# A change to a kernel

A Trainium2 kernel in raw Bass. Each change is traced through the code before it is run; then its result is given, and at the end why.

## The inputs

From the reference program:

~~~python
kernel_name = 'mk_decoder_preln_d1_seqx_r2_84d666'
~~~

The reference program's inputs, by name, type and shape:

~~~text
x: float32 [16, 100, 512]
ctx_1024: float32 [16, 722, 512]
L0_attn_WQ: float32 [512, 2048]
L0_attn_bQ: float32 [2048]
L0_attn_WK: float32 [512, 512]
L0_attn_bK: float32 [512]
L0_attn_WV: float32 [512, 2048]
L0_attn_bV: float32 [2048]
L0_attn_WO: float32 [512, 512]
L0_attn_bO: float32 [512]
L0_attn_sink_scalars: float32 [64]
L0_attn_v_nulls: float32 [64, 32]
L0_xattn_Wq: float32 [512, 512]
L0_xattn_bq: float32 [512]
L0_xattn_Wk: float32 [512, 512]
L0_xattn_bk: float32 [512]
L0_xattn_Wv: float32 [512, 512]
L0_xattn_bv: float32 [512]
L0_xattn_Wo: float32 [512, 512]
L0_xattn_bo: float32 [512]
L0_ffn_w_freq_real: float32 [512, 512]
L0_ffn_w_freq_imag: float32 [512, 512]
L0_ffn_bias: float32 [512]
~~~

## The kernel

This version passes the check below. Parts that the changes do not touch are left out, as marked.

~~~python
from contextlib import ExitStack
import numpy as np
import concourse.bass as bass
import concourse.mybir as mybir
F32 = mybir.dt.float32
F32R = mybir.dt.float32r
ALU = mybir.AluOpType
ACT = mybir.ActivationFunctionType
AX = mybir.AxisListType
B, T, D, KV = 16, 100, 512, 722
DH, NH, NBR = 32, 16, 4
CC = D // 128
BRANCHES = [(16, 0), (128, 16), (128, 0), (256, 144)]
LIVE = [br for br, (high, low) in enumerate(BRANCHES) if low < T]
NL = len(LIVE)
# ... lines 16 to 20 left out
REMOVED = -3.0e38
class At:
    def __init__(self, const, reg=None, factor=1):
        self.const, self.reg, self.factor = const, reg, factor
    def next(self, n=1):
        return At(self.const + n, self.reg, self.factor)
    def count(self, per, k):
        n = self.const * per + k
        return n if self.reg is None else self.reg * (self.factor * per) + n
def need(eng, sem, value):
    if not isinstance(value, int) or value > 0:
        eng.wait_ge(sem, value)
# ... lines 33 to 56 left out
FOLDS = ("pp", "mp", "pm", "mm")
EVEN, BETWEEN, ODD = slice(0, D // 2 + 1), slice(1, D // 2), slice(D // 2 + 1, D)
class Early:
    def __init__(self, nc, A, ctx):
        self.signs_in, self.w_in = (ctx.enter_context(nc.semaphore(n)) for n in ("early_signs_in", "early_w_in"))
        self.fold_in = [ctx.enter_context(nc.semaphore(f"early_fold_in{c}")) for c in range(CC)]
        with ExitStack() as below:
            sb = lambda n, s: below.enter_context(nc.sbuf_tensor("early_" + n, s, F32))
# ... lines 65 to 68 left out
    def load(self, sp):
        A = self.A
        sp.dma_start(self.signs[:, :, :, :], A["fold_signs"]).then_inc(self.signs_in, 16)
        for c in range(CC):
            rows = slice(128 * c, 128 * c + 128)
            for n in FOLDS:
                sp.dma_start(self.fold[n][:, c, :], A["W" + n][rows, :]).then_inc(self.fold_in[c], 16)
# ... lines 76 to 79 left out
def self_program(nc, A, early, x1_dram, y3_dram):
    NQ = NL * D
# ... lines 82 to 87 left out
    RING = NH * NL * T // D
    SV = 2
    with ExitStack() as ctx:
        sb = lambda n, s, d=F32: ctx.enter_context(nc.sbuf_tensor("sa_" + n, s, d))
        ps = lambda n, s: ctx.enter_context(nc.psum_tensor("sa_" + n, s, F32))
        sem = lambda n: ctx.enter_context(nc.semaphore("sa_" + n))
# ... lines 94 to 97 left out
        ident = sb("ident", [128, 128])
# ... lines 99 to 112 left out
        V = sb("V", [T + 1, NL, D])
# ... lines 114 to 121 left out
        staged = [sem(f"staged{r}") for r in range(RING)]
# ... lines 123 to 159 left out
        def spread(c, k):
            at = DH * k + c
# ... lines 162 to 178 left out
        def _(sp):
            for u, (w, cols, _, _, c, _) in enumerate(UNITS):
                if u >= RING:
                    sp.wait_ge(hi_made, u - RING + 1)
                    sp.wait_ge(lo_made, u - RING + 1)
                sp.dma_start(stage[u % RING], w[128 * c:128 * c + 128, cols]).then_inc(staged[u % RING], 16)
# ... lines 185 to 202 left out
        def _(pool):
# ... lines 204 to 209 left out
            pool.dma_start(V[T:T + 1, :, :].rearrange("p n d -> p (n d)"),
                           V[0:1, :, :].rearrange("p n d -> p (n d)")).then_inc(null_in, 16)
# ... lines 212 to 214 left out
            one = pool.to_reg(1.0)
            def body(b, cur, prev, nxt, far):
# ... lines 217 to 248 left out
                if far:
                    pool.wait_ge(var_ready, b.next(2).count(1, 1))
# ... lines 251 to 254 left out
        def _(act):
            for u, (_, _, high, _, c, to) in enumerate(UNITS):
                act.wait_ge(staged[u % RING], 16 * (u // RING + 1))
                act.activation(high[:, c, to], stage[u % RING], ACT.Copy).then_inc(hi_made, 1)
# ... lines 259 to 262 left out
            act.activation(exp0, tanh0, ACT.Exp).then_inc(sink_steps, 1)
            act.activation(es3[:, :], r3[:, :], ACT.Exp).then_inc(sink_steps, 1)
# ... lines 265 to 270 left out
            def body(b, cur, prev, nxt, far):
                bn = b.next()
                def value(br):
                    act.wait_ge(v_mm, b.count(NL, br + 1))
                    act.activation(V[0:T, br, :], pp[0:T, v_bank(br), :], ACT.Copy).then_inc(v_ready, 1)
                if cur:
                    need(act, num_mm, b.count(HK, 0))
# ... lines 278 to 281 left out
                if prev:
                    need(act, y_mm, b.count(1, -1))
                    for n in range(NL):
                        act.wait_ge(rb_mm, b.count(HK * NL, HK * (n + 1 - NL)))
                        act.activation(rb[:, n, :], rb_bank[n], ACT.Copy).then_inc(rb_ready, 1)
                for g in range(QC // 4):
                    if cur and g == 1:
                        value(2)
                    if cur:
                        act.wait_ge(hT_mm, b.count(QC // 4, g + 1))
                        act.activation(qkTh[:, 4 * g:4 * g + 4, :], heads(pp[:, hT_bank(g), 0:4 * T], 4),
                                       ACT.Copy).then_inc(hT_hi, 1)
                    if nxt and g == 1:
                        act.wait_ge(xT_mm, bn.count(1, 1))
                        act.activation(xTh[:, :, :], heads(pt[:, 0:CC * T], CC), ACT.Copy).then_inc(xT_hi, 1)
                for g in range(QB + 1):
                    if cur and g < NH // 4:
                        for h in range(4 * g, 4 * g + 4):
                            act.wait_ge(s_mm, b.count(NH, h + 1))
                            act.activation(E[0:T, h, :, :], heads(pq[0:T, h % 4, 0:NL * T], NL), ACT.Exp).then_inc(e_ready, 1)
                    if nxt and g:
                        n = g - 1
                        if n == 0:
                            need(act, hT_mm, bn.count(QC // 4, 0))
# ... lines 306 to 309 left out
        def _(dve):
            for u, (_, _, high, low, c, to) in enumerate(UNITS):
                dve.wait_ge(hi_made, u + 1)
                dve.tensor_tensor(low[:, c, to], stage[u % RING], high[:, c, to].bitcast(F32),
# ... lines 314 to 317 left out
            dve.tensor_tensor(V[0:1, :, :].rearrange("p n d -> p (n d)"), rq[0:1, 0:NQ], qk[0:1, D:D + NQ],
# ... lines 319 to 334 left out
            cos3, sin3 = (t[:, :].unsqueeze(1).broadcast_to((T, NH, half)) for t in (cos, sin))
            ta, tb = (heads(tmp[:, NH * half * n:NH * half * (n + 1)], NH) for n in range(2))
            def body(b, cur, prev, nxt, far):
                bn = b.next()
                def rope(n):
# ... lines 340 to 343 left out
                    then(dve.tensor_tensor(q, q, ss[:, NH * n:NH * n + NH].unsqueeze(2).broadcast_to((T, NH, DH)), ALU.mult))
# ... lines 345 to 353 left out
                def statistics():
                    dve.wait_ge(x_in, b.next(2).count(16, 16))
                    row_stats(dve, order, xin[:, :], stats[:, :], mv[:, :], var_ready)
                def normalised():
                    need(dve, xT_mm, b.count(1, 2))
                    dve.wait_ge(rstd_ready, b.next(2).count(1, 1))
# ... lines 360 to 400 left out
                if prev:
                    need(dve, x1_out, b.count(16, -16))
# ... lines 403 to 408 left out
                if nxt:
                    at = bn.const if bn.reg is None else bn.reg + bn.const
                    dve.tensor_reduce(xsum[:, :, bass.ds(at, 1)], xT[:, :, :], AX.X, ALU.add).then_inc(sum_ready, 1)
# ... lines 412 to 424 left out
                if cur and not nxt:
                    each = lambda t: t[:, :].unsqueeze(2).broadcast_to((128, CC, B))
# ... lines 427 to 442 left out
        def _(pe):
# ... lines 444 to 453 left out
            def body(b, cur, prev, nxt, far):
                bn = b.next()
                def turn(g):
# ... lines 457 to 459 left out
                    elif g == 2:
# ... lines 461 to 463 left out
                    for i in range(4):
                        last = pe.transpose(pp[:, hT_bank(g), T * i:T * i + T],
                                            rq[:, 128 * (4 * g + i):128 * (4 * g + i) + 128], ident[0:T, 0:T])
                    last.then_inc(hT_mm, 1)
                if prev:
# ... lines 469 to 472 left out
                    for n in range(NL):
                        for g in range(CC):
                            for k in range(HK):
                                rows = slice(DH * k, DH * k + DH)
# ... lines 477 to 485 left out
                if nxt:
                    pe.wait_ge(xn_ready, bn.count(1, 1))
                    need(pe, rb_ready, b.count(NL, 0))
                    for c in range(CC):
                        last = pe.transpose(pt[:, T * c:T * c + T], xn[:, 128 * c:128 * c + 128], ident[0:T, 0:T])
# ... lines 491 to 508 left out
                for n in range(QB):
                    if cur:
                        for h in range(4 * n, 4 * n + 4):
                            if h < 4:
                                need(pe, num_used, b.count(NL, 0))
                            else:
                                pe.wait_ge(e_ready, b.count(NH, h - 3))
                            rows, g = slice(DH * (h % 4), DH * (h % 4) + DH), h // 4
# ... lines 517 to 520 left out
                    if nxt:
# ... lines 522 to 525 left out
                        cols = slice(D * n, D * n + D)
                        for c in range(CC):
                            last = split3(pe, pp[0:T, qk_bank(n), :], xTh[:, c, :], xTl[:, c, :],
                                          WqkH[:, c, cols], WqkL[:, c, cols], c == 0, c == CC - 1)
                        last.then_inc(qk_mm, 1)
                if cur and not nxt:
                    pe.wait_ge(sum_ready, B)
                    pe.wait_ge(x1_ready, b.count(1, 0))
                    for o in range(CC):
                        for c in range(CC):
                            at = NQ - SV * D + 128 * o
                            last = pe.matmul(pw[:, B * o:B * o + B], Wv[:, c, at:at + 128], xsum[:, c, :],
# ... lines 538 to 545 left out
                if cur:
# ... lines 547 to 558 left out
                    for c in range(CAP):
                        g, n = divmod(c, NL)
                        for k in range(HK):
                            h = HK * g + k
                            last = pe.matmul(pq[DH * k:DH * k + DH, n, T * g:T * g + T],
                                             V[0:T + 1, n, DH * h:DH * h + DH], E[0:T + 1, h, n, :],
# ... lines 565 to 568 left out
class Tile:
    REST = 4 * T - 3 * 128
    def __init__(self, i):
        self.i = i
        self.rest = i == 12
        self.g, self.t = divmod(i, 3)
        self.rows = 4 * self.REST if self.rest else 128
        self.dims = 128 if self.rest else 2 * DH
    def blocks(self):
        if self.rest:
            return [(DH * g, slice(self.REST * g, self.REST * (g + 1)), 3 * DH, g, slice(T - self.REST, T))
                    for g in range(4)]
        out = []
        for n in range(2):
            h = self.t + n
            lo, hi = max(128 * self.t, T * h), min(128 * self.t + 128, T * h + T)
            out.append((DH * n, slice(lo - 128 * self.t, hi - 128 * self.t), DH * h, self.g, slice(lo - T * h, hi - T * h)))
        return out
def cross_program(nc, A, early, x1_dram, y3_dram, out_dram):
    NT = 13
    STEPS = [[Tile(i) for i in range(NT)][2 * s:2 * s + 2] for s in range(7)]
    TILES = [t for s in STEPS for t in s]
    KC = 6
    HALF = 3 * 128
# ... lines 593 to 599 stand in the diff
    FIRST_SLICES = sorted(SLICES, key=lambda x: x[1])
    PLAN = [([12], [13]), ([], [0, 1]), ([2], [3]), ([4, 5], [6]), ([], [7, 8, 9]), ([10], []), ([], [11])]
    FIRST_PLAN = [([8, 9, 10], [11, 12, 13]), ([], [0, 1]), ([2], [3]), ([4], []), ([], []), ([], []), ([5, 6, 7], [])]
    for plan in (PLAN, FIRST_PLAN):
        assert [n for a, b in plan[1:] + plan[:1] for n in a + b] == list(range(NSL))
    with ExitStack() as ctx:
        sb = lambda n, s, d=F32: ctx.enter_context(nc.sbuf_tensor("ca_" + n, s, d))
        ps = lambda n, s: ctx.enter_context(nc.psum_tensor("ca_" + n, s, F32))
        sem = lambda n: ctx.enter_context(nc.semaphore("ca_" + n))
        chunks = lambda t, n: t.rearrange("p (c d) -> p c d", c=n)
        KH, K32, KL, V = [None, None], [None, None], [None, None], [None, None]
        def own(p):
            KH[p] = sb(f"KH{p}", [128, CC, KV], F32R)
            with ExitStack() as below:
                K32[p] = below.enter_context(nc.sbuf_tensor(f"ca_K32{p}", [128, CC, KV], F32))
            KL[p] = sb(f"KL{p}", [128, CC, KV], F32R)
            V[p] = sb(f"V{p}", [128, KC, D])
# ... lines 617 to 619 left out
        S = [sb(f"S{r}", [128, KV]) for r in range(SLOTS)]
        W = [sb(f"W{r}", [128, KV]) for r in range(RING)]
# ... lines 622 to 626 left out
        ident = sb("ident", [128, 128])
# ... lines 628 to 631 left out
        raw = sb("raw", [128, 2, 2, HALF])
        cH, cL = sb("cH", [128, CC, HALF], F32R), sb("cL", [128, CC, HALF], F32R)
        QH, QL = sb("QH", [128, CC, 4 * T], F32R), sb("QL", [128, CC, 4 * T], F32R)
        REST = Tile.REST
# ... lines 636 to 642 stand in the diff
        stats, mv = sb("stats", [T, 6]), sb("mv", [T, 2])
        rstd, center = sb("rstd", [T, 1]), sb("center", [T, 1])
        xT, qT = sb("xT", [128, CC, T]), sb("qT", [128, CC, T])
        with ExitStack() as below:
            acc = below.enter_context(nc.psum_tensor("ca_acc", [128, 2 * CC, 512], F32))
        pS, pT = ps("pS", [128, 1024]), ps("pT", [128, 1024])
        pO, pF, pX = ps("pO", [128, 512]), ps("pF", [128, 2, 512]), ps("pX", [128, 512])
        scores = pS[:, SPLIT:SPLIT + KV]
        NUM, DEN = 0, 2 * T
        GROUPS = 5
        PARTS = 2 * (NT - 1) + 1
# ... lines 654 to 661 left out
        kv_mm, kv_out, k_hi, k_lo = sem("kv_mm"), sem("kv_out"), sem("k_hi"), sem("k_lo")
# ... lines 663 to 668 left out
        s_mm, s_ready, shift_ready, e_ready = sem("s_mm"), sem("s_ready"), sem("shift_ready"), sem("e_ready")
        peaked, removed = sem("peaked"), sem("removed")
        picked, f_ready, z_ready, rz_ready, p_ready = (sem(n) for n in ("picked", "f_ready", "z_ready", "rz_ready", "p_ready"))
        pt_mm, pt_ready, o_mm, o_kept, ot_ready = (
            sem(n) for n in ("pt_mm", "pt_ready", "o_mm", "o_kept", "ot_ready"))
        y_mm, y_kept, x2_ready, x2f_ready, f_mm, out_ready = (
            sem(n) for n in ("y_mm", "y_kept", "x2_ready", "x2f_ready", "f_mm", "out_ready"))
        SETUP = [(ident[:, :], A["ident"]), (tail_keys[:, :], A["tail_keys"]),
                 (bq[:, :], A["xbq"]), (bk[:, :], A["xbk"]), (bv[:, :], A["xbv"]),
                 (WqT[:, :, :], A["WqT"].rearrange("(c p) o -> p c o", p=128)),
                 (WoT[:, :, :], A["WoT"].rearrange("(c p) o -> p c o", p=128)),
                 (bias_o[:, :], A["xbo"][0:1, :].broadcast_to((T, D))),
                 (bias_f[:, :], A["ffn_bias"][0:1, :].broadcast_to((T, D)))]
# ... lines 682 to 693 stand in the diff
            return b.next(-1), ({0: 10, 1: 11, 2: 12, 3: 9}[t.i] if n == 4 else NT - n + t.i)
        def each_batch(eng, body):
            body(At(-1), 1, tiles=False, prev=False, nxt=True)
            body(At(0), 0, tiles=True, prev=False, nxt=True)
            for n in range(1, B - 1):
                body(At(n), n % 2, tiles=True, prev=True, nxt=True)
            body(At(B - 1), 1, tiles=True, prev=True, nxt=False)
            body(At(B), 0, tiles=False, prev=True, nxt=False)
        def batch_of(dram, b, n):
            i = b.const + n if b.reg is None else b.reg * b.factor + (b.const + n)
            return dram[bass.ds(i, 1)].rearrange("o t d -> (o t) d")
        def tiles_at(s, b, par, tiles, prev, nxt):
            nb, np_ = b.next(1), 1 - par
            pb = b.next(-1)
            cur = [(b, par, t) for t in STEPS[s]] if tiles else []
            if s:
                last = [(b, par, t) for t in STEPS[s - 1]] if tiles else []
            else:
                last = [(pb, 1 - par, t) for t in STEPS[6]] if prev else []
            if s < 6:
                coming = [(b, par, t) for t in STEPS[s + 1]] if tiles else []
            else:
                coming = [(nb, np_, t) for t in STEPS[0]] if nxt else []
            if s > 1:
# ... lines 718 to 726 stand in the diff
            return t.g if t.t == 2 else None
        def slices(s, part, b, par, tiles, nxt):
            if s == 0:
                return [(b, par, n) for n in plan_of(b)[s][part]] if tiles else []
            return [(b.next(), 1 - par, n) for n in plan_of(b.next())[s][part]] if nxt else []
        def plan_of(b):
            return PLAN if b.const else FIRST_PLAN
        def slice_of(b, n):
            return (SLICES if b.const else FIRST_SLICES)[n]
        def context_of(b, half):
            return (cH, cL) if b.const or half == 0 else (cH0, cL0)
        block = ctx.enter_context(nc.Block())
        @block.sync
        def _(sp):
            def load_context(b, half):
                k0, kn = HALVES[half]
                i = b.const + 1 if b.reg is None else b.reg * b.factor + (b.const + 1)
                for piece in range(2):
                    need(sp, ctx_hi, b.next().count(4, 2 * half + piece - 1))
                    need(sp, ctx_lo, b.next().count(4, 2 * half + piece - 1))
                    src = A["ctxT"][bass.ds(i, 1), 256 * piece:256 * piece + 256, k0:k0 + kn]
                    sp.dma_start(raw[:, piece, :, 0:kn], src.rearrange("o (c p) k -> p (o c) k", p=128)).then_inc(ctx_in[piece], 16)
            def body(b, par, tiles, prev, nxt):
# ... lines 750 to 754 left out
                if nxt:
                    need(sp, x1T_mm, b.count(1, 1))
# ... lines 757 to 771 left out
        def _(pool):
            for i in range(B):
                pool.dma_start(x1_dram[i], y3_dram[i:i + 1, :].broadcast_to((T, D)),
# ... lines 775 to 781 left out
            def key_low(bn, pn, n):
                half, _, g = slice_of(bn, n)
# ... lines 784 to 788 left out
            def context_low(bn, piece):
                kn, cs = HALVES[piece // 2][1], slice(2 * (piece % 2), 2 * (piece % 2) + 2)
                if piece % 2 == 0:
                    pool.wait_ge(kv_mm, bn.count(NSL, 7 * (piece // 2)))
# ... lines 793 to 795 left out
            def shifts(tb, tp, t):
                r, rows = ring(t, tp), slice(0, t.rows)
                pool.wait_ge(peaked, tb.count(NT, t.i + 1))
                pool.tensor_scalar(shift[rows, r:r + 1], top[r][rows, 0:1], -SCALE, None,
                                   ALU.mult).then_inc(shift_ready, 1)
            def weights(tb, tp, t):
# ... lines 802 to 811 stand in the diff
                pool.tensor_tensor(rZ[rows, k:k + 1], Z[rows, r:r + 1], minus_one[rows, :], ALU.pow).then_inc(rz_ready, 1)
            def scales(done):
                order.after(order.mark(pool.tensor_tensor(rstd[:, :], mv[:, 1:2], minus_half[:, :], ALU.pow)))
                pool.tensor_scalar(center[:, :], mv[:, 0:1], rstd[:, :], -1.0, ALU.mult, ALU.mult).then_inc(done, 1)
            def place_output(tb, tp, t):
                n = group_of(t)
                if n is None or t.rest:
                    return
                if n == 0:
                    need(pool, y_mm, tb.count(1, 0))
                pool.wait_ge(o_kept, tb.count(GROUPS, n + 1))
                pool.tensor_tensor(ctxT[:, n, :], NR[:, 0, :], NR[:, 1, :], ALU.mult).then_inc(ot_ready, 1)
            def query_low(bn):
                pool.drain()
                for h in range(4):
                    rows, cols = slice(DH * h, DH * h + DH), slice(T * h, T * h + T)
                    pool.wait_ge(q_hi, bn.count(5, h + 1))
                    need(pool, q_lo, bn.count(5, h))
                    pool.tensor_tensor(QL[rows, :, cols], qT[rows, :, :], QH[rows, :, cols].bitcast(F32),
# ... lines 831 to 833 left out
                pool.tensor_tensor(chunks(RL[3 * DH:128, :], 4)[:, :, 0:REST], qT[3 * DH:128, :, T - REST:T],
                                   chunks(RH[3 * DH:128, :], 4)[:, :, 0:REST].bitcast(F32),
                                   ALU.subtract).then_inc(q_lo, 1)
                pool.wait_ge(q_lo, bn.count(5, 5))
# ... lines 838 to 845 stand in the diff
                        inverse(*x)
                    for x in cur:
                        shifts(*x)
# ... lines 849 to 854 left out
                        pool.tensor_tensor(x2[:, :], x2[:, :], xin[:, :], ALU.add).then_inc(x2_ready, 1)
                    if s == 5 and tiles and nxt:
                        query_low(bn)
# ... lines 858 to 865 stand in the diff
                    if s in (0, 3) and tiles and nxt:
                        for piece in range(2):
                            context_low(bn, 2 * (s // 3) + piece)
# ... lines 869 to 878 left out
        def _(pe):
# ... lines 880 to 896 left out
            def project(bn, pn, n):
                half, kind, k = slice_of(bn, n)
                k0, kn = HALVES[half]
                if n % 7 == 0 or not bn.const and n == 4:
                    pe.wait_ge(ctx_lo, bn.count(4, 2 * half + 2))
                need(pe, kv_out, bn.count(NSL, n - 1))
                cH, cL = context_of(bn, half)
                for c in range(CC):
                    if kind == "K":
                        cols = slice(128 * k, 128 * k + 128)
                        last = split3(pe, pF[:, n % 2, 0:kn], WkH[:, c, cols], WkL[:, c, cols],
                                      cH[:, c, 0:kn], cL[:, c, 0:kn], c == 0, c == CC - 1)
                    else:
                        keys = slice(KEY0[k] - k0, KEY0[k] - k0 + 128)
# ... lines 911 to 913 left out
            def transposed(x, done):
                for c in range(CC):
                    last = pe.transpose(pX[:, T * c:T * c + T], x[:, 128 * c:128 * c + 128], ident[0:T, 0:T])
                last.then_inc(done, 1)
            def score(tb, tp, t):
                if t.i == 0 or t.rest:
                    pe.wait_ge(q_lo, tb.count(5, 5 if t.rest else 4))
                if t.t == 0 or t.rest:
                    pe.wait_ge(k_lo, tb.count(8, 5 + min(t.g, 3)))
                need(pe, s_ready, tb.count(NT, t.i))
                parts = [(slice(0, 512 - SPLIT), slice(SPLIT, 512)), (slice(512 - SPLIT, KV), slice(512, KV + SPLIT))]
                for keys, cols in parts:
                    out = pS[0:t.rows, cols]
                    if t.rest:
                        for g in range(4):
                            rows = slice(t.rows * g, t.rows * g + t.rows)
                            last = split3(pe, out, RH[:, rows], RL[:, rows], KH[tp][:, g, keys], KL[tp][:, g, keys],
                                          g == 0, g == 3)
                    else:
                        rows = slice(128 * t.t, 128 * t.t + 128)
                        last = split3(pe, out, QH[:, t.g, rows], QL[:, t.g, rows],
                                      KH[tp][:, t.g, keys], KL[tp][:, t.g, keys], True, True)
                last.then_inc(s_mm, 1)
            def weights_T(tb, tp, t):
                pe.wait_ge(p_ready, tb.count(NT, t.i + 1))
# ... lines 939 to 982 stand in the diff
                        pe.wait_ge(M_ready, CC)
                    if coming:
                        score(*coming[0])
                    if s == 5 and prev:
                        pe.wait_ge(x2T_ready, b.count(1, 0))
                        for c in range(CC):
                            ins = pe.matmul(pX[0:T, :], xT[:, c, :], M[:, c, :], start=c == 0, stop=c == CC - 1)
# ... lines 990 to 997 stand in the diff
                        pe.wait_ge(xn1_ready, bn.count(1, 1))
                        transposed(xin, x1T_mm)
                    if len(old) > 1:
                        weights_T(*old[1])
                    if len(coming) > 1:
                        score(*coming[1])
                    if s == 2 and tiles and not prev:
                        pe.wait_ge(q_ready, bn.count(CC, CC))
                        for c in range(CC):
                            ins = pe.matmul(pX[0:T, :], bv[:, c:c + 1].broadcast_to((128, T)), WoT[:, c, :],
                                            start=c == 0, stop=c == CC - 1)
                        ins.then_inc(bias_mm, 1)
                    if s == 2 and prev:
                        if nxt:
                            pe.wait_ge(q_ready, bn.count(CC, CC))
                        pe.wait_ge(ot_ready, b.count(GROUPS, 0))
# ... lines 1014 to 1016 left out
                    for x in slices(s, 1, b, par, tiles, nxt):
# ... lines 1018 to 1022 left out
                                ins = pe.matmul(pX[:, T * o:T * o + T], WqT[:, c, 128 * o:128 * o + 128], xT[:, c, :],
                                                start=c == 0, stop=c == CC - 1)
                        ins.then_inc(q_mm, 1)
                    if s == 4 and prev:
# ... lines 1027 to 1033 stand in the diff
            act.wait_ge(early.w_in, 16 * len(WSPLIT))
            for u, (wh, _, c) in enumerate(WSPLIT):
                act.activation(wh[:, c, :], early.staged[u][:, :], ACT.Copy).then_inc(w_hi, 1)
            for c in range(CC):
                act.wait_ge(spread_mm, c + 1)
                act.activation(spread[:, c, :], acc[:, CC + c, :], ACT.Copy).then_inc(spread_ready, 1)
# ... lines 1040 to 1042 left out
            def context_high(bn, piece):
                kn, cs = HALVES[piece // 2][1], slice(2 * (piece % 2), 2 * (piece % 2) + 2)
                if piece % 2 == 0 and bn.const:
                    act.wait_ge(kv_mm, bn.count(NSL, 7 * (piece // 2)))
                act.wait_ge(ctx_in[piece % 2], bn.count(32, 16 * (piece // 2 + 1)))
                high, _ = context_of(bn, piece // 2)
                act.activation(high[:, cs, 0:kn], raw[:, piece % 2, :, 0:kn], ACT.Copy).then_inc(ctx_hi, 1)
            def keep(bn, pn, n):
                half, kind, k = slice_of(bn, n)
                act.wait_ge(kv_mm, bn.count(NSL, n + 1))
                if kind == "V":
                    scale = tail_keys[:, 0:1] if k == KC - 1 else 1.0
                    act.activation(V[pn][:, k, :], pF[:, n % 2, :], ACT.Copy, scale=scale).then_inc(kv_out, 1)
# ... lines 1056 to 1058 left out
                act.activation(whole, pF[:, n % 2, 0:kn], ACT.Identity, bias=bk[:, k:k + 1]).then_inc(kv_out, 1)
                act.wait_ge(kv_out, bn.count(NSL, n + 1))
                act.activation(KH[pn][:, k, k0:k0 + kn], whole, ACT.Copy).then_inc(k_hi, 1)
            def exps_left(tb, tp, t):
                r, rows = ring(t, tp), slice(0, t.rows)
                ob, oi = before(tb, t, RING)
                act.wait_ge(picked, tb.count(NT, t.i + 1))
                act.wait_ge(shift_ready, tb.count(NT, t.i + 1))
                act.activation(W[r][rows, :], W[r][rows, :], ACT.Exp, bias=shift[rows, r:r + 1],
                               scale=SCALE).then_inc(f_ready, 1)
                need(act, rz_ready, ob.count(NT, oi + 1))
                act.activation(top[r][rows, :], top[r][rows, :], ACT.Exp, bias=shift[rows, r:r + 1],
                               scale=SCALE, accum_out=Z[rows, r:r + 1]).then_inc(z_ready, 1)
            def exps(tb, tp, t):
# ... lines 1073 to 1089 stand in the diff
                if n is None:
                    return
                need(act, ot_ready, tb.count(GROUPS, n))
                act.wait_ge(o_mm, parts_done(tb, t))
                src = pO[:, 0:4 * T].rearrange("p (a g q) -> p a g q", a=2, g=2)[:, :, n % 2, :]
                out = NR[:, :, :]
                if t.rest:
                    src, out = (x[3 * DH:128, :, 0:4 * REST] for x in (src, out))
                act.activation(out, src, ACT.Copy).then_inc(o_kept, 1)
# ... lines 1099 to 1107 stand in the diff
                        need(act, s_mm, b.count(NT, NT - 1 if tiles else 0))
                        act.wait_ge(q_ready, bn.count(CC, CC))
                        for h in range(4):
                            rows = slice(DH * h, DH * h + DH)
                            act.activation(QH[rows, :, T * h:T * h + T], qT[rows, :, :], ACT.Copy).then_inc(q_hi, 1)
                    if coming:
                        keep_scores(*coming[0])
                    if s == (5 if tiles else 2) and nxt:
                        need(act, s_mm, b.count(NT, NT if tiles else 0))
                        act.activation(chunks(RH[3 * DH:128, :], 4)[:, :, 0:REST], qT[3 * DH:128, :, T - REST:T],
# ... lines 1118 to 1124 stand in the diff
                        act.activation(xT[:, :, :], chunks(pX[:, 0:CC * T], CC), ACT.Copy).then_inc(x1T_ready, 1)
                    if len(old) > 1:
                        keep_weights_T(*old[1])
                    if len(coming) > 1:
                        keep_scores(*coming[1])
                    if s == 4 and prev:
                        act.wait_ge(rstd2_ready, b.count(1, 0))
                        act.activation(xin[:, :], x2[:, :], ACT.Identity, bias=center[:, 0:1],
# ... lines 1133 to 1138 left out
                    if s == 0 and nxt:
                        act.wait_ge(rstd1_ready, bn.count(1, 1))
                        act.activation(xin[:, :], xin[:, :], ACT.Identity, bias=center[:, 0:1],
                                       scale=rstd[:, 0:1]).then_inc(xn1_ready, 1)
                    if s == 0 and not tiles and nxt:
                        for c in range(CC):
                            act.wait_ge(M_mm, c + 1)
                            act.activation(M[:, c, :], acc[:, c, :], ACT.Copy, scale=1.0 / D).then_inc(M_ready, 1)
                    for x in slices(s, 1, b, par, tiles, nxt):
                        keep(*x)
                    if s == 2 and prev:
                        act.wait_ge(x1T_mm, bn.count(1, 1) if nxt else b.count(1, 1) if tiles else b.count(1, 0))
                        act.wait_ge(y_mm, b.count(1, 0))
                        act.activation(xin[:, :], pX[0:T, :], ACT.Copy).then_inc(y_kept, 1)
                    if s == 1 and nxt:
                        act.wait_ge(q_mm, bn.count(1, 1))
                        for c in range(CC):
                            act.activation(qT[:, c, :], pX[:, T * c:T * c + T], ACT.Identity,
                                           bias=bq[:, c:c + 1]).then_inc(q_ready, 1)
                    if s == 4 and prev:
                        act.wait_ge(x2T_mm, b.count(1, 1))
                        act.activation(xT[:, :, :], chunks(pX[:, 0:CC * T], CC), ACT.Copy).then_inc(x2T_ready, 1)
                    if s in (0, 3) and tiles and nxt:
                        for piece in range(2):
                            context_high(bn, 2 * (s // 3) + piece)
# ... lines 1164 to 1171 stand in the diff
            each_batch(act, body)
        @block.vector
        def _(dve):
            order = Order(dve, dve_order)
            fold, signs = early.fold, early.signs
            dve.wait_ge(early.signs_in, 16)
            for c in range(CC):
# ... lines 1179 to 1181 left out
                for f in (1, 2, 3):
                    for kind in range(2):
                        cols = ODD if kind else (EVEN if FOLDS[f] == "pm" else BETWEEN)
                        if kind in done:
                            order.after(done[kind])
                        ins = dve.scalar_tensor_tensor(
                            folded[:, c, cols], fold[FOLDS[f]][:, c, cols], signs[:, c, f, kind:kind + 1],
                            folded[:, c, cols], ALU.mult, ALU.add)
# ... lines 1190 to 1193 left out
            dve.memset(pO[:, :], 0.0).then_inc(zeroed, 1)
            for u, (wh, wl, c) in enumerate(WSPLIT):
# ... lines 1196 to 1198 left out
            def first_context_low(bn, piece):
                kn, cs = HALVES[piece // 2][1], slice(2 * (piece % 2), 2 * (piece % 2) + 2)
# ... lines 1201 to 1204 left out
            def first_query_low():
                dve.wait_ge(zeroed, 5)
                for h in range(4):
                    rows, cols = slice(DH * h, DH * h + DH), slice(T * h, T * h + T)
                    dve.wait_ge(q_hi, h + 1)
                    dve.tensor_tensor(QL[rows, :, cols], qT[rows, :, :], QH[rows, :, cols].bitcast(F32),
                                      ALU.subtract).then_inc(q_lo, 1)
                dve.wait_ge(q_hi, 5)
                dve.tensor_tensor(chunks(RL[3 * DH:128, :], 4)[:, :, 0:REST], qT[3 * DH:128, :, T - REST:T],
                                  chunks(RH[3 * DH:128, :], 4)[:, :, 0:REST].bitcast(F32),
                                  ALU.subtract).then_inc(q_lo, 1)
# ... lines 1216 to 1222 stand in the diff
                        first_context_low(bn, 1)
                    for tb, tp, t in cur:
                        r, rows = ring(t, tp), slice(0, t.rows)
# ... lines 1226 to 1232 stand in the diff
                            if k:
                                if k == 1:
                                    dve.wait_ge(removed, tb.count(NT, t.i + 1))
                                else:
                                    order.after(n_of[t.i])
                                n_of[t.i] = order.mark(dve.max(top[r][rows, 8 * k:8 * k + 8], W[r][rows, :]))
                        for tb, tp, t in cur:
                            r, rows = ring(t, tp), slice(0, t.rows)
                            eight = top[r][rows, 8 * k:8 * k + 8]
                            if k == 0:
# ... lines 1243 to 1249 stand in the diff
                            if k == TOPK // 8 - 1:
                                ins.then_inc(picked, 1)
                            else:
# ... lines 1253 to 1256 left out
                        if k == 3 and s == 1 and prev:
                            dve.wait_ge(ot_ready, b.count(GROUPS, -1))
                            dve.wait_ge(o_kept, b.count(GROUPS, 0))
                            rest = [chunks(NR[3 * DH:128, i, 0:4 * REST], 4) for i in range(2)]
                            dve.tensor_tensor(ctxT[3 * DH:128, :, T - REST:T], rest[0], rest[1],
# ... lines 1262 to 1287 left out
def kernel(**inputs):
# ... lines 1289 to 1292 left out
    cols = lambda v: np.ascontiguousarray(v.reshape(-1, 128).T)
# ... lines 1294 to 1310 left out
    arrays = {
        "cos": f32(np.cos(rope)), "sin": f32(np.sin(rope)), "ident": np.eye(128, dtype=np.float32),
# ... lines 1313 to 1319 left out
        "bV_cols": cols(a["L0_attn_bV"]), "v_nulls_cols": cols(a["L0_attn_v_nulls"]),
        "sinks_cols": cols(np.repeat(a["L0_attn_sink_scalars"], DH)),
        "WqT": swap(a["L0_xattn_Wq"]), "WkT": swap(a["L0_xattn_Wk"]),
        "WvT": swap(a["L0_xattn_Wv"]), "WoT": swap(a["L0_xattn_Wo"]),
        "xbq": cols(a["L0_xattn_bq"]), "xbk": cols(a["L0_xattn_bk"]),
        "xbv": cols(a["L0_xattn_bv"]), "xbo": row(a["L0_xattn_bo"]),
# ... lines 1326 to 1334 left out
~~~

## The check

Each version is built for the chip and then run in the instruction-level simulator with its race detector on. The run must end, and the outputs must be finite and agree with the reference within bounds. A version can fail by a data race, a semaphore race, a deadlock, NaN or inf, wrong values, a read of memory that it has not written, or a refusal by the build. The simulator fills memory that was never written with NaN and refuses most reads of bytes that still belong to an earlier tile.

## Change 1, to the kernel above

~~~diff
--- before.py
+++ after.py
@@ -593,7 +593,7 @@
     HALVES = [(0, HALF), (HALF, KV - HALF)]
     KEY0 = [128 * k for k in range(KC - 1)] + [KV - 128]
     SPLIT = 150
-    RING, SLOTS = 4, 7
+    RING, SLOTS = 4, 6
     SLICES = [(half, kind, n) for half in range(2) for kind, n in
               [("K", g) for g in range(4)] + [("V", 3 * half + k) for k in range(3)]]
     NSL = len(SLICES)
@@ -636,7 +636,7 @@
         RH, RL = (sb(n, [128, 5 * 4 * REST], F32R) for n in ("RH", "RL"))
         top = [sb(f"top{r}", [128, TOPK]) for r in range(RING)]
         shift, Z, rZ = (sb(n, [128, r]) for n, r in (("shift", RING), ("Z", RING), ("rZ", SLOTS)))
-        PT = sb("PT", [128, KC, 128])
+        PT = [sb(f"PT{n}", [128, KC, 128]) for n in range(2)]
         NR = sb("NR", [128, 2, T])
         ctxT = sb("ctxT", [128, CC, T])
         xin, x2 = (sb(n, [T, D]) for n in ("xin", "x2"))
@@ -682,12 +682,13 @@
         WSPLIT = [(WkH, WkL, c) for c in range(CC)] + [(WvH, WvL, c) for c in range(CC)]
         def ring(t, b_par):
             return (t.i + 2 * b_par) % RING
-        def slot(t):
-            return SLOTS - 1 if t.rest else 2 * (t.i // 2 % 3) + t.i % 2
+        def slot(b, t):
+            return 2 * ((len(STEPS) * b.const + t.i // 2) % 3) + t.i % 2
         def slot_before(b, t):
-            if t.rest:
-                return b.next(-1), t.i
-            return (b, t.i - 6) if t.i >= 6 else (b.next(-1), t.i + 6)
+            i = b.const * NT + t.i - 1
+            while slot(At(i // NT), TILES[i % NT]) != slot(b, t):
+                i -= 1
+            return At(i // NT), i % NT
         def before(b, t, n):
             if t.i >= n:
                 return b, t.i - n
@@ -718,9 +719,13 @@
                 old = [(b, par, t) for t in STEPS[s - 2]] if tiles else []
             else:
                 old = [(pb, 1 - par, t) for t in STEPS[5 + s]] if prev else []
-            return cur, last, old, coming
-        def parts_done(b, t, before=False):
-            return b.count(PARTS, 2 * t.i if before else min(2 * t.i + 2, PARTS))
+            if s > 2:
+                older = [(b, par, t) for t in STEPS[s - 3]] if tiles else []
+            else:
+                older = [(pb, 1 - par, t) for t in STEPS[4 + s]] if prev else []
+            return cur, last, old, coming, older
+        def parts_done(b, t):
+            return b.count(PARTS, min(2 * (t.i - t.i % 2) + 4, PARTS))
         def group_of(t):
             if t.rest:
                 return GROUPS - 1
@@ -802,10 +807,10 @@
                 r, rows = ring(t, tp), slice(0, t.rows)
                 pool.wait_ge(e_ready, tb.count(NT, t.i + 1))
                 pool.wait_ge(f_ready, tb.count(NT, t.i + 1))
-                k = slot(t)
+                k = slot(tb, t)
                 pool.tensor_tensor(S[k][rows, :], S[k][rows, :], W[r][rows, :], ALU.subtract).then_inc(p_ready, 1)
             def inverse(tb, tp, t):
-                r, k, rows = ring(t, tp), slot(t), slice(0, t.rows)
+                r, k, rows = ring(t, tp), slot(tb, t), slice(0, t.rows)
                 ob, oi = slot_before(tb, t)
                 need(pool, o_mm, parts_done(ob, Tile(oi)))
                 pool.wait_ge(z_ready, tb.count(NT, t.i + 1))
@@ -838,8 +843,10 @@
             def body(b, par, tiles, prev, nxt):
                 bn, pn = b.next(), 1 - par
                 for s in range(7):
-                    cur, last, old, coming = tiles_at(s, b, par, tiles, prev, nxt)
+                    cur, last, old, coming, older = tiles_at(s, b, par, tiles, prev, nxt)
                     first, second = (slices(s, part, b, par, tiles, nxt) for part in range(2))
+                    for x in older:
+                        place_output(*x)
                     for x in last:
                         weights(*x)
                     for x in last:
@@ -858,8 +865,6 @@
                     for x in first + second:
                         if slice_of(x[0], x[2])[1] == "K":
                             key_low(*x)
-                    for x in old:
-                        place_output(*x)
                     if s == 3 and prev:
                         pool.wait_ge(var2_ready, b.count(1, 0))
                         scales(rstd2_ready)
@@ -939,44 +944,55 @@
                 need(pe, pt_ready, tb.count(NT, t.i))
                 for k in range(KC):
                     last = pe.transpose(pT[:, 128 * k:128 * k + t.rows],
-                                        S[slot(t)][0:t.rows, KEY0[k]:KEY0[k] + 128], ident[0:t.rows, 0:t.rows])
+                                        S[slot(tb, t)][0:t.rows, KEY0[k]:KEY0[k] + 128], ident[0:t.rows, 0:t.rows])
                 last.then_inc(pt_mm, 1)
-            def values(tb, tp, t):
-                r = slot(t)
+            def rest_values(tb, tp, t):
+                r, n = slot(tb, t), t.rows
                 pe.wait_ge(pt_ready, tb.count(NT, t.i + 1))
                 pe.wait_ge(rz_ready, tb.count(NT, t.i + 1))
-                if t.i == 0:
-                    pe.wait_ge(kv_out, tb.count(NSL, NSL))
-                if t.rest:
-                    pe.wait_ge(o_kept, tb.count(GROUPS, 3))
-                elif t.t == 0:
-                    need(pe, o_kept, tb.count(GROUPS, max(t.g - 1, 0)))
-                if t.rest:
-                    n = t.rows
-                    pe.matmul(pO[3 * DH:128, DEN:DEN + n], rZ[0:n, r:r + 1].broadcast_to((n, DH)), ident[0:n, 0:n],
-                              start=True, stop=True)
-                    for g in range(4):
-                        at = NUM + REST * g
-                        for k in range(KC):
-                            last = pe.matmul(pO[3 * DH:128, at:at + REST], V[tp][:, k, 128 * g + 3 * DH:128 * g + 128],
-                                             PT[:, k, REST * g:REST * g + REST], start=k == 0, stop=k == KC - 1)
-                    last.then_inc(o_mm, 1)
-                    return
-                at = T * (t.g % 2)
-                for _, cols, to, g, q in t.blocks():
+                pe.wait_ge(o_kept, tb.count(GROUPS, 3))
+                pe.matmul(pO[3 * DH:128, DEN:DEN + n], rZ[0:n, r:r + 1].broadcast_to((n, DH)), ident[0:n, 0:n],
+                          start=True, stop=True)
+                for g in range(4):
+                    at = NUM + REST * g
+                    for k in range(KC):
+                        last = pe.matmul(pO[3 * DH:128, at:at + REST], V[tp][:, k, 128 * g + 3 * DH:128 * g + 128],
+                                         PT[t.i % 2][:, k, REST * g:REST * g + REST], start=k == 0, stop=k == KC - 1)
+                last.then_inc(o_mm, 1)
+            def strip_order(sizes):
+                at, order = {}, []
+                for n, (strip, columns) in enumerate(sizes):
+                    for k in range(KC):
+                        order.append((at.get(strip, 0), n, k))
+                        at[strip] = at.get(strip, 0) + columns
+                return [(n, k) for _, n, k in sorted(order)]
+            def values(one, two):
+                blocks = []
+                for tb, tp, t in (one, two):
+                    if t.i == 0:
+                        pe.wait_ge(kv_out, tb.count(NSL, NSL))
+                    if t.t == 0:
+                        need(pe, o_kept, tb.count(GROUPS, max(t.g - 1, 0)))
+                    blocks += [(tb, tp, t, x) for x in t.blocks()]
+                tb, tp, t = two
+                pe.wait_ge(pt_ready, tb.count(NT, t.i + 1))
+                pe.wait_ge(rz_ready, tb.count(NT, t.i + 1))
+                for tb, tp, t, (_, cols, to, g, q) in blocks:
+                    r, at = slot(tb, t), T * (g % 2)
                     pe.matmul(pO[to:to + DH, DEN + at + q.start:DEN + at + q.stop],
                               rZ[:, r:r + 1].broadcast_to((128, DH)), ident[:, cols], start=True, stop=True)
-                for k in range(KC):
-                    for _, cols, to, g, q in t.blocks():
-                        last = pe.matmul(pO[to:to + DH, NUM + at + q.start:NUM + at + q.stop],
-                                         V[tp][:, k, 128 * g + to:128 * g + to + DH], PT[:, k, cols],
-                                         start=k == 0, stop=k == KC - 1)
-                        if k == KC - 1:
-                            last.then_inc(o_mm, 1)
+                for n, k in strip_order([(x[2], x[4].stop - x[4].start) for _, _, _, x in blocks]):
+                    tb, tp, t, (_, cols, to, g, q) = blocks[n]
+                    at = T * (g % 2)
+                    last = pe.matmul(pO[to:to + DH, NUM + at + q.start:NUM + at + q.stop],
+                                     V[tp][:, k, 128 * g + to:128 * g + to + DH], PT[t.i % 2][:, k, cols],
+                                     start=k == 0, stop=k == KC - 1)
+                    if k == KC - 1:
+                        last.then_inc(o_mm, 1)
             def body(b, par, tiles, prev, nxt):
                 bn = b.next()
                 for s in range(7):
-                    cur, last, old, coming = tiles_at(s, b, par, tiles, prev, nxt)
+                    cur, last, old, coming, older = tiles_at(s, b, par, tiles, prev, nxt)
                     if old:
                         weights_T(*old[0])
                     if coming and not tiles:
@@ -990,8 +1006,8 @@
                         ins.then_inc(f_mm, 1)
                     for x in slices(s, 0, b, par, tiles, nxt):
                         project(*x)
-                    if old:
-                        values(*old[0])
+                    if len(old) == 1:
+                        rest_values(*old[0])
                     if s == 1 and nxt:
                         if b.const == 1:
                             pe.wait_ge(bias_ready, 1)
@@ -1027,7 +1043,7 @@
                         pe.wait_ge(xn2_ready, b.count(1, 0))
                         transposed(xin, x2T_mm)
                     if len(old) > 1:
-                        values(*old[1])
+                        values(*old)
             each_batch(pe, body)
         @block.scalar
         def _(act):
@@ -1073,17 +1089,17 @@
                 r, rows = ring(t, tp), slice(0, t.rows)
                 act.wait_ge(removed, tb.count(NT, t.i + 1))
                 act.wait_ge(shift_ready, tb.count(NT, t.i + 1))
-                act.activation(S[slot(t)][rows, :], S[slot(t)][rows, :], ACT.Exp, bias=shift[rows, r:r + 1],
+                act.activation(S[slot(tb, t)][rows, :], S[slot(tb, t)][rows, :], ACT.Exp, bias=shift[rows, r:r + 1],
                                scale=SCALE).then_inc(e_ready, 1)
             def keep_scores(tb, tp, t):
                 ob, oi = slot_before(tb, t)
                 need(act, pt_mm, ob.count(NT, oi + 1))
                 act.wait_ge(s_mm, tb.count(NT, t.i + 1))
-                act.activation(S[slot(t)][0:t.rows, :], scores[0:t.rows, :], ACT.Copy).then_inc(s_ready, 1)
+                act.activation(S[slot(tb, t)][0:t.rows, :], scores[0:t.rows, :], ACT.Copy).then_inc(s_ready, 1)
             def keep_weights_T(tb, tp, t):
-                need(act, o_mm, parts_done(tb, t, before=True))
+                need(act, o_mm, tb.count(PARTS, 2 * (t.i - t.i % 2)))
                 act.wait_ge(pt_mm, tb.count(NT, t.i + 1))
-                act.activation(PT[:, :, 0:t.rows], chunks(pT[:, 0:KC * 128], KC)[:, :, 0:t.rows],
+                act.activation(PT[t.i % 2][:, :, 0:t.rows], chunks(pT[:, 0:KC * 128], KC)[:, :, 0:t.rows],
                                ACT.Copy).then_inc(pt_ready, 1)
             def keep_output(tb, tp, t):
                 n = group_of(t)
@@ -1099,9 +1115,12 @@
             def body(b, par, tiles, prev, nxt):
                 bn, pn = b.next(), 1 - par
                 for s in range(7):
-                    cur, last, old, coming = tiles_at(s, b, par, tiles, prev, nxt)
+                    cur, last, old, coming, older = tiles_at(s, b, par, tiles, prev, nxt)
                     if old:
                         keep_weights_T(*old[0])
+                    for x in older:
+                        if not x[2].rest:
+                            keep_output(*x)
                     for x in last:
                         exps_left(*x)
                     if s == (5 if tiles else 2) and nxt:
@@ -1118,7 +1137,7 @@
                                        ACT.Copy).then_inc(q_hi, 1)
                     for x in slices(s, 0, b, par, tiles, nxt):
                         keep(*x)
-                    if old:
+                    if len(old) == 1:
                         keep_output(*old[0])
                     if s == 1 and nxt:
                         act.wait_ge(x1T_mm, bn.count(1, 1))
@@ -1164,8 +1183,6 @@
                     if s == 1 and not tiles and nxt:
                         for piece in range(2):
                             context_high(bn, 2 + piece)
-                    if len(old) > 1:
-                        keep_output(*old[1])
                     if s == 6 and prev:
                         act.wait_ge(out_ready, b.count(1, 0))
                         act.dma_start(batch_of(out_dram, b, -1), x2[:, :]).then_inc(x2_free, 16)
@@ -1216,7 +1233,7 @@
             def body(b, par, tiles, prev, nxt):
                 bn, pb = b.next(), b.next(-1)
                 for s in range(7):
-                    cur, last, old, coming = tiles_at(s, b, par, tiles, prev, nxt)
+                    cur, last, old, coming, older = tiles_at(s, b, par, tiles, prev, nxt)
                     n_of = {}
                     if s == 0 and not tiles and nxt:
                         first_context_low(bn, 0)
@@ -1226,7 +1243,7 @@
                         ob, oi = before(tb, t, RING)
                         need(dve, z_ready, ob.count(NT, oi + 1))
                         dve.wait_ge(s_ready, tb.count(NT, t.i + 1))
-                        dve.max(top[r][rows, 0:8], S[slot(t)][rows, :]).then_inc(peaked, 1)
+                        dve.max(top[r][rows, 0:8], S[slot(tb, t)][rows, :]).then_inc(peaked, 1)
                     for k in range(TOPK // 8):
                         for tb, tp, t in cur:
                             r, rows = ring(t, tp), slice(0, t.rows)
@@ -1243,7 +1260,7 @@
                                 ob, oi = before(tb, t, RING)
                                 need(dve, p_ready, ob.count(NT, oi + 1))
                                 dve.wait_ge(peaked, tb.count(NT, t.i + 1))
-                                dve.match_replace(W[r][rows, :], eight, S[slot(t)][rows, :], REMOVED).then_inc(removed, 1)
+                                dve.match_replace(W[r][rows, :], eight, S[slot(tb, t)][rows, :], REMOVED).then_inc(removed, 1)
                                 continue
                             order.after(n_of[t.i])
                             ins = dve.match_replace(W[r][rows, :], eight, W[r][rows, :], REMOVED)
~~~

### Trace

1. The hunks in order.
 - `SLOTS` goes from 7 to 6: S has six buffers, rZ six columns.
 - PT becomes two buffers `[128, KC, 128]`, chosen by `t.i % 2`.
 - `slot(b, t)` follows the global step; `slot_before` searches backward.
 - `tiles_at` also returns `older` (three steps back). `parts_done` rounds up to the end of a pair.
 - Pool: new slot arguments; `place_output` moves from `old` to `older`, at the head of the step.
 - PE: `rest_values` for tile 12; `values(one, two)` for a pair at the end of the step, blocks merged by `strip_order`, bank pO, semaphore o_mm.
 - ACT: `keep_weights_T` waits for the pair start. `keep_output` runs on `older` after `keep_weights_T(*old[0])`, with tile 12 still on `old`; the call at the end of the step is removed.
 - DVE: slot arguments only.

2. Slots. With G = 7b + s, the slot is 2*(G % 3) + i % 2. Batch 0 uses 0,1 / 2,3 / 4,5 / 0,1 / 2,3 / 4,5 and tile 12 uses 0; batch 1 starts at 2,3. For b=0, i=0 the search passes tiles 12, 11, 10, 9 of batch -1 and ends at tile 8, slot 0: `need` gets -13+9 = -4 and skips. Batch 1 tile 4 (G=9) takes slot 0 after tile 12 of batch 0. Tile 5 takes slot 1, whose last user is tile 7 of batch 0, because step 6 has no odd tile. `while slot(...) != slot(b, t)` finds both.

3. Is S overwritten too early? Tile G is transposed at step G+2, and `keep_scores` for G+3 runs in that step. It waits `pt_mm, ob.count(NT, oi + 1)`. PE issues `weights_T(*old[0])` before `score(*coming[0])`, and `weights_T(*old[1])` before `score(*coming[1])`, so the wait is reachable. The transpose waited p_ready, which comes after the exps and the subtraction. This closes.

4. rZ column reuse. `inverse` of a tile at G runs on pool at G+1 and waits for the whole pair at G-3. Tiles 8,9 give 25b + 20, tiles 10,11 give 24, and tile 12 gives min(28, 25) = 25. PE issues these values by step G-1. No cycle, no overwrite.

5. PT reuse. `need(act, o_mm, tb.count(PARTS, 2 * (t.i - t.i % 2)))` gives 0 for tiles 0,1, 4 for 2,3, 20 for 10,11, and 24 for tile 12: all earlier pairs. `values` waits pt_ready and rz_ready of `two`, which cover `one`, since both are counted in tile order. Both PT buffers are written for 128 rows first. Tile 12 reads only REST*4 = 64 columns of PT[0], which ACT wrote.

6. Can `strip_order` break accumulation? Pair 0,1 has blocks (strip, columns) (0,100), (32,28), (32,72), (64,56). Block 1 gets keys 0 to 140, and block 2 starts at 168, so the two groups in strip 32 are sequential. Pair 2,3 uses four distinct strips; pair 4,5 has 64 twice, with 56 then 44 columns, again sequential. A `start` clears bits only in the written quadrants, as the Trainium skill's PSUM page states, so interleaving strips is safe. The denominator matmuls are complete single groups issued first. Each block increments o_mm once, 4 per pair, and every wait uses pair totals.

7. Reuse of pO columns. Tile 6 waits o_kept 5b+1 (group 0 from step 1, kept at ACT step 4; values at step 5). Tile 9 waits 5b+2 (group 1 kept at step 5; values at step 6). Tile 0 waits 5b. Columns are protected and the waits reachable.

8. NR and ctxT. Group 3 is kept at ACT s=1 and placed by pool at s=1; tile 12 is kept later in ACT s=1 after `need(act, ot_ready, ... n)` with n=4. DVE at k=3, s=1 waits ot_ready 5b-1 and o_kept 5b; PE at s=2 waits ot_ready 5b. Pool's s=1 place depends on ACT's s=1 head, which depends on PE's `weights_T` of tile 12, fed by pool's s=0 `weights`. No deadlock appears in the printed lines.

9. Space. S loses 2888 bytes per partition, PT gains 3072, and rZ loses 4: growth is 180 bytes. The total cannot be formed from the printed lines.

10. Does any `keep_output` read pO while PE writes it? pO is `[128, 512]` F32, one bank. The Trainium skill on PSUM says accesses by two engines to one bank and quadrant collide even at disjoint columns.
 For pairs: ACT at step s runs `keep_weights_T(*old[0])`, `keep_output` of `older`, then `keep_weights_T(*old[1])`. PE's `values` waits pt_ready of `old[1]`, issued after that read; ACT is strict FIFO per the TensorE page. Ordered.

11. The same test for tile 12, at s=1. `old` is [12] and `older` is tiles 10, 11. ACT issues `keep_weights_T(12)`, raising pt_ready, and only then `keep_output(11)`, which reads pO on all 128 partitions at columns 100:200 and 300:400. `rest_values` waits pt_ready for 12, rz_ready for 12 (pool `inverse` at s=0), and `pe.wait_ge(o_kept, tb.count(GROUPS, 3))`. That count covers groups 0, 1, 2 only; group 3 is the read in question. It then writes partitions 96:128, columns 200:264 and 0:64. Same bank, same quadrant, and none of these waits comes after the read. In the old code `keep_output(11)` ended ACT's s=0, ahead of `keep_weights_T(12)`, so pt_ready implied it; the move removes that order.

12. Does anything else separate them? `keep_output(11)` waits o_mm 24, already required by `keep_weights_T(12)`, and ot_ready for group 2, placed by pool at s=0. In mid batches PE has `score(*coming[0])` between the transposes and `rest_values`, which may hide the overlap in time. In `body(At(B), ..., nxt=False)` there are no `coming` tiles and no slices: PE goes from `weights_T(12)` to `rest_values`. Once pt_ready rises, PE writes pO just as ACT starts the read. The overlap is then nearly unavoidable. Correction to step 7: its waits protect columns, but not the bank for tile 12.

13. Ranking. Slots, PT, o_mm counts and accumulation order hold. The one fault found is the unordered pair of PE `rest_values` and ACT `keep_output` of tile 11 in pO's bank, partitions 96:128. The bytes are disjoint, so values would stay right; the failure depends on the checker treating it as a PSUM bank conflict, which the check's race category would cover. The forecast is a data race of that kind, with a pass left if only bytes are compared.

Verdict before the run: it fails with a data race (chance of passing: 34 in 100).

### Result

The version failed with a data race.

~~~text
PsumBankConflict: PSUM bank conflict (core 0): PE WRITE(ca_pO) and the earlier Activation READ(ca_pO) both use PSUM bank 4, partitions 96-127, and nothing orders them: the earlier instruction is Activation instruction #695 and engine PE is only synchronized with Activation instructions through #694.
Prior Instruction I-23371 : ACT Activation wait:S[ca_o_mm]>=24 out=[dt.float32@ca_NR_set:[[200, 128], [1, 200]]] in=[dt.float32@ca_pO_set+100:[[512, 128], [200, 2], [1, 100]], 0, 1, 0] func=ActivationFunctionType.Copy  update:S[ca_o_kept]++1
Current Instruction I-13377 :  PE Matmult wait:S[ca_o_kept]>=3 out=[dt.float32@ca_pO_set+49352:[[512, 32], [1, 64]]] in=[dt.float32@ca_ident_set:[[128, 64], [1, 64]], dt.float32@ca_rZ_set:[[6, 64], [0, 32]]] start_tensor_calc=True stop_tensor_calc=True tile_size=(64, 32) tile_position=(0, 96) 
~~~

## Trying a fix

Step 11 found this. Activation #695 is the `ca_o_kept` read of group 3 (`ca_o_mm` >= 24); the Matmult is the denominator in `rest_values`, whose wait of 3 stops at group 2, while pt_ready reaches only #694. The repair tried here counts group 3 in PE's wait.

~~~diff
--- before.py
+++ after.py
@@ -951,5 +951,5 @@
                 pe.wait_ge(pt_ready, tb.count(NT, t.i + 1))
                 pe.wait_ge(rz_ready, tb.count(NT, t.i + 1))
-                pe.wait_ge(o_kept, tb.count(GROUPS, 3))
+                pe.wait_ge(o_kept, tb.count(GROUPS, 4))
                 pe.matmul(pO[3 * DH:128, DEN:DEN + n], rZ[0:n, r:r + 1].broadcast_to((n, DH)), ident[0:n, 0:n],
                           start=True, stop=True)
~~~

The fourth `o_kept` increment of a batch belongs to the read of tile 11, so PE's first write for tile 12 now follows it. That read needs o_mm 24 and group 2 placed, both supplied without tile 12's values, so no cycle appears. Pairs stay ordered through pt_ready of their second tile. The remaining risk is a hidden race in left-out lines; the build already fitted the buffers. Chance of passing: 90 in 100.

The patched version passed the check.

The patched version passed, so the wait for 4 closes the reported conflict, though it was not run on a chip. It cures the fault without more order than needed: group 3's own read supplies the fourth count. It gives up only an overlap of that read with tile 12's matmuls, which the bank forbids; the change stays whole. That "pt_ready reaches only #694" is a likely reading; the message names no semaphore there. By the printed lines, running tile 11's `keep_output` ahead of `keep_weights_T` of tile 12 would also restore the order; that was not run.

## Why change 1 failed

The deciding rule, in the checker's report and in the Trainium skill's PSUM page, is that two engines must be kept apart per bank and quadrant, whatever the columns.

The same short wait stood in the passing kernel. There `keep_output(*old[1])` ran at the end of ACT's s=0, ahead of tile 12's copy, so pt_ready carried the order.

By that page colliding reads mostly return wrong data, so an overlap on a chip would do harm; neither version was run on one.

The trace in hindsight. The forecast before the run was right, and step 11 decided it. Step 13 is false in "values would stay right": disjoint bytes do not protect a colliding read on a chip. Step 4 is too general in "waits for the whole pair at G-3": for tile 5 of a batch after the first, step G-3 holds only tile 12, and its `inverse` waits for tile 7's pair of the batch before, the last user of that rZ column, as step 2 has it. The order that step 4 needs still holds.

Step 12's timing claim, "nearly unavoidable" in `body(At(B), ...)`, is a guess that no run timed; the report's counts belong to tile 12 of batch 0, with the scores of the next tiles still in PE's path. The result settles step 13's doubt whether the checker compares only bytes: it compares bank and partitions. The patched version passed with every body in the run.

To carry over. When a PSUM read is moved later on its engine, past an instruction whose semaphore the next user of that bank and quadrant on another engine waits on, check that some wait still puts that user after the read, whether it counts the read itself or something ordered after it. Judge by bank and quadrant, not by columns.
